# A change to a kernel

A Trainium2 kernel in Tile for eight cores. Each change is traced through the code before it is run; then its result is given, and at the end why.

## The inputs

From the reference program:

~~~python
kernel_name = 'mk_early_fusion_d1_tok_img768_r4_2d7279'
~~~

The reference program's inputs, by name, type and shape, before any split over the cores:

~~~text
x: bfloat16 [32, 3, 224, 224]
txt: bfloat16 [32, 77, 192]
L0_tok_W: bfloat16 [192, 768]
L0_tok_b: bfloat16 [192]
L0_ffn_fc1_w: bfloat16 [768, 192]
L0_ffn_fc1_b: bfloat16 [768]
L0_ffn_fc2_w: bfloat16 [192, 768]
L0_ffn_fc2_b: bfloat16 [192]
L0_ffn_gate_pair: bfloat16 [6, 2, 192]
L0_ffn_atom_in_w: bfloat16 [5, 768, 192]
L0_ffn_atom_in_b: bfloat16 [5, 768]
L0_ffn_atom_out_w: bfloat16 [5, 192, 768]
L0_ffn_atom_out_b: bfloat16 [5, 192]
L0_ffn_balance_bias: bfloat16 [6, 2]
~~~

## The kernel

This version passes the check below.

~~~python
from concourse import mybir, bass
from concourse.libnrt import PhysicalAddress, get_dma_mask_from_physical, logical_to_physical_core_id
BF = mybir.dt.bfloat16
F32 = mybir.dt.float32
ALU = mybir.AluOpType
AF = mybir.ActivationFunctionType
AX = mybir.AxisListType
EPS = 1e-5
NEG = -30000.0
SC = 1.0 / (192.0 ** 0.5)
ROWS = ("core_a", "core_b", "hbm")
def input_shard_spec():
    return {
        "x": (ROWS, None, None, None),
        "txt": (ROWS, None, None),
        "L0_ffn_atom_in_w": (None, ROWS, None),
        "L0_ffn_atom_in_b": (None, ROWS),
        "L0_ffn_atom_out_w": (None, None, ROWS),
    }
def kernel(tc, ins, outs):
    nc = tc.nc
    x, txt, out = ins["x"], ins["txt"], outs[0]
    tokW, tokb = ins["L0_tok_W"], ins["L0_tok_b"]
    fc1w, fc1b = ins["L0_ffn_fc1_w"], ins["L0_ffn_fc1_b"]
    fc2w, fc2b = ins["L0_ffn_fc2_w"], ins["L0_ffn_fc2_b"]
    gate, ainw, ainb = ins["L0_ffn_gate_pair"], ins["L0_ffn_atom_in_w"], ins["L0_ffn_atom_in_b"]
    aoutw, aoutb, balb = ins["L0_ffn_atom_out_w"], ins["L0_ffn_atom_out_b"], ins["L0_ffn_balance_bias"]
    land2 = nc.dram_tensor("land_t", [8, 68, 192], BF)
    GROUPS = [list(range(8))]
    with (
        tc.sbuf_pool(name="sb", bufs=1) as sb,
        tc.sbuf_pool(name="wk", bufs=3) as wk,
        tc.psum_pool(name="ps", bufs=8) as pp,
    ):
        def psum(shape, dtype=F32):
            return pp.tile(shape, dtype, name="pst", tag="ps")
        V, A, G, T = nc.vector, nc.scalar, nc.gpsimd, nc.tensor
        lands = [sb.tile([128, 8, 2, 192], BF, name=f"land{b}") for b in range(4)]
        PE, ACT, DVE, POOL, SP = mybir.EngineType.PE, mybir.EngineType.Activation, mybir.EngineType.DVE, mybir.EngineType.Pool, mybir.EngineType.SP
        ones = sb.tile([128, 128], BF, name="ones")
        V.memset(ones[:], 1.0)
        ident = sb.tile([128, 128], BF, name="ident")
        V.memset(ident[:], 0.0)
        wsb = sb.tile([96, 2, 2048], BF, name="wsb")
        xc = sb.tile([48, 4, 96], BF, name="xc")
        txtb = sb.tile([125, 2, 192], BF, name="txtb")
        xs = sb.tile([112, 2, 4096], BF, name="xs")
        h_t2 = sb.tile([128, 192], BF, name="h_t2")
        gt = sb.tile([24, 2, 192], BF, name="gt")
        bb = sb.tile([24, 2], BF, name="bb")
        ain_s = sb.tile([96, 992], BF, name="ain_s")
        aout_s = sb.tile([96, 992], BF, name="aout_s")
        ainT = sb.tile([97, 992], BF, name="ainT")
        aoutT = sb.tile([97, 5, 192], BF, name="aoutT")
        fc1s = sb.tile([128, 1184], BF, name="fc1s")
        fc2s = sb.tile([96, 2, 768], BF, name="fc2s")
        fc1T = sb.tile([97, 2, 768], BF, name="fc1T")
        fc2T = sb.tile([128, 6, 192], BF, name="fc2T")
        b2bc = sb.tile([128, 192], BF, name="b2bc")
        V.memset(xs[:, :, 3136:4096], 0.0)
        nc.sync.dma_start(out=wsb[:, :, 0:768], in_=tokW.rearrange("(k p) f -> p k f", p=96))
        for c in range(3):
            nc.scalar.dma_start(out=xc[16 * c:16 * c + 16], in_=x[:, c, 0:16, 0:96].rearrange("b p w -> p b w"))
        def load_x(b):
            q, h = b // 2, b % 2
            for c in range(3):
                nc.sync.dma_start(
                    out=xs[64 * h + 16 * c:64 * h + 16 * c + 16, q, 0:3136].rearrange("p (h w) -> p h w", w=224),
                    in_=x[b, c].rearrange("(h p) w -> p h w", p=16))
        G.affine_select(out=ident[:], in_=ident[:], pattern=[[-1, 128]], compare_op=ALU.not_equal, fill=1.0, base=0, channel_multiplier=1)
        load_x(0)
        load_x(1)
        for h in range(2):
            nc.gpsimd.dma_start(out=txtb[64 * h:64 * h + 60], in_=txt[h:4:2, 0:60, :].rearrange("b t d -> t b d"))
        for h in range(2):
            nc.gpsimd.dma_start(out=txtb[64 * h + 60:64 * h + 61], in_=tokb[None, None, :].to_broadcast([1, 2, 192]))
        load_x(2)
        load_x(3)
        nc.sync.dma_start(out=h_t2[:], in_=txt[:, 45:77, :])
        nc.sync.dma_start(out=gt[:], in_=gate[None].to_broadcast([4, 6, 2, 192]))
        nc.sync.dma_start(out=bb[:], in_=balb[None].to_broadcast([4, 6, 2]))
        nc.sync.dma_start(out=fc1s[:, 0:1152], in_=fc1w.rearrange("(p i) d -> p (i d)", i=6))
        nc.sync.dma_start(out=fc2s[:], in_=fc2w.rearrange("(k p) h -> p k h", p=96))
        nc.sync.dma_start(out=fc1T[96:97, 1, :].rearrange("o (i p) -> o i p", i=6), in_=fc1b[None].rearrange("o (p i) -> o i p", i=6))
        nc.sync.dma_start(out=b2bc[:], in_=fc2b[None].to_broadcast([128, 192]))
        nc.sync.dma_start(out=ain_s[:, 0:960].rearrange("p (a d) -> p a d", a=5), in_=ainw.rearrange("a h d -> h a d"))
        nc.sync.dma_start(out=aout_s[:, 0:960].rearrange("p (a d) -> p a d", a=10), in_=aoutw.rearrange("a (k p) h -> p (a k) h", p=96))
        G.memset(ainT[96:97, :], 0.0)
        nc.sync.dma_start(out=ainT[96:97, 0:960].rearrange("p (a k d) -> p a k d", a=5, k=2)[:, :, 1, :], in_=ainb[None])
        nc.sync.dma_start(out=aoutT[96:97], in_=aoutb[None])
        V.memset(wsb[:].rearrange("p k (a f) -> p k a f", a=2)[:, :, :, 768:1024].bitcast(F32), 0.0)
        for k in range(2):
            V.tensor_copy(wsb[:, k, 1024:1792], wsb[:, k, 0:768])
        e0 = sb.tile([128, 128], BF, name="e0")
        V.memset(e0[:], 0.0)
        for h in range(2):
            G.affine_select(out=e0[:], in_=e0[:], pattern=[[0, 128]], compare_op=ALU.not_equal, fill=1.0, base=-60 - 64 * h, channel_multiplier=1)
        zero = sb.tile([128, 128], BF, name="zero")
        V.memset(zero[:], 0.0)
        mR = sb.tile([128, 128], BF, name="mR")
        G.affine_select(out=mR[:], in_=zero[:], pattern=[[-1, 128]], compare_op=ALU.is_ge, fill=NEG, base=0, channel_multiplier=1)
        def sub_mask(name, P, blk, nb, lo=0):
            t = sb.tile([P, P], BF, name=name)
            G.affine_select(out=t[:].rearrange("p (b n) -> p b n", b=nb), in_=mR[0:P, 0:P].rearrange("p (b n) -> p b n", b=nb),
                            pattern=[[blk, nb], [0, blk]], compare_op=ALU.is_ge, fill=NEG, base=blk - 1, channel_multiplier=-1)
            if lo:
                G.memset(t[:].rearrange("p (b n) -> p b n", b=nb)[:, :, 0:lo], NEG)
            return t
        mRc = sub_mask("mRc", 24, 6, 4)
        e1 = sb.tile([128, 128], BF, name="e1")
        V.memset(e1[:], 0.0)
        for h in range(2):
            G.affine_select(out=e1[:, 68:128], in_=e1[:, 68:128], pattern=[[1, 60]], compare_op=ALU.not_equal, fill=1.0, base=64 * h, channel_multiplier=-1)
            G.affine_select(out=e1[:, 0:68], in_=e1[:, 0:68], pattern=[[0, 68]], compare_op=ALU.not_equal, fill=1.0, base=-60 - 64 * h, channel_multiplier=1)
        mR2 = sub_mask("mR2", 128, 32, 4, 15)
        gsend = sb.tile([128, 4, 24], BF, name="gsend")
        V.memset(gsend[:], 0.0)
        hid = sb.tile([97, 384], BF, name="hid")
        yv = [sb.tile([128, 2, 224], BF, name=f"yv{b}") for b in range(4)]
        yvt = sb.tile([128, 224], BF, name="yvt")
        yvc = sb.tile([24, 194], BF, name="yvc")
        for b in range(4):
            V.memset(yv[b][:, :, 192:224], 0.0)
        V.memset(yvt[:, 192:224], 0.0)
        y2s = [sb.tile([128, 2, 224], BF, name=f"y2s{b}") for b in range(4)]
        y2st = sb.tile([128, 224], BF, name="y2st")
        for t in y2s:
            V.memset(t[:, :, 192:224], 0.0)
        V.memset(y2st[:, 192:224], 0.0)
        V.memset(ain_s[:, 960:992], 0.0)
        V.memset(aout_s[:, 960:992], 0.0)
        V.memset(fc1s[:, 1152:1184], 0.0)
        V.memset(ainT[0:96, 960:992], 0.0)
        y2T = [sb.tile([97, 2, 256], BF, name=f"y2T{b}") for b in range(4)]
        y2Tt = sb.tile([97, 2, 68], BF, name="y2Tt")
        sel = sb.tile([128, 68], BF, name="sel")
        G.tensor_copy(sel[:].rearrange("p (b n) -> p b n", b=4), ident[:].rearrange("p (b n) -> p b n", b=4)[:, :, 15:32])
        pl = sb.tile([128, 8, 2, 192], BF, name="pl")
        parts = sb.tile([128, 2, 192], BF, name="parts")
        ev = sb.tile([128, 4, 8, 24], BF, name="ev")
        WT = sb.tile([128, 16, 192], BF, name="WT")
        warm_in = sb.tile([128, 2], F32, name="warm_in")
        V.memset(warm_in[:], 0.0)
        nh = sb.tile([128, 2], F32, name="nh")
        V.memset(nh[:], -0.5)
        ph = sb.tile([128, 2], F32, name="ph")
        V.memset(ph[:], 0.5)
        def ln_rstd(srcs, P, n):
            st = wk.tile([128, n, 6], F32, name=f"st{n}")
            mv = wk.tile([128, n, 2], F32, name=f"mv{n}")
            rs = wk.tile([128, n, 1], F32, name=f"rs{n}")
            for j in range(n):
                V.bn_stats(st[:P, j], srcs[j])
            for j in range(n):
                V.bn_aggr(mv[:P, j], st[:P, j])
            V.tensor_scalar(rs[:P], mv[:P, :, 1:2], EPS, None, ALU.add)
            G.tensor_tensor(rs[:P], rs[:P], nh[:P, 0:n, None], ALU.pow)
            return mv, rs
        def normalize(dst, src, mv, rs, j, P):
            V.tensor_scalar(dst, src, mv[:P, j, 0:1], rs[:P, j], ALU.subtract, ALU.mult)
        def rowmax_neg(src, dst):
            V.tensor_reduce(dst, src, AX.X, ALU.max, negate=True)
        def warm():
            w = psum([128, 512])
            for _ in range(8):
                T.matmul(w[:].rearrange("p (a b) -> p a b", a=4), lhsT=ones[:], rhs=ones[:, None, :].to_broadcast([128, 4, 128]), start=True, stop=True)
            for t in (parts[:].rearrange("p a b -> p (a b)").rearrange("p (a b) -> p a b", b=128), pl[:].rearrange("p r a b -> p (r a b)").rearrange("p (a b) -> p a b", b=128)):
                A.copy(t, zero[:, None, :].to_broadcast([128, t.shape[1], 128]))
            A.activation(warm_in[:, 1:2], warm_in[:, 0:1], AF.Exp)
        def w_tok():
            for g in range(4):
                pw_ps = psum([128, 4, 192], BF)
                for u in range(4):
                    pw = 4 * g + u
                    for k in range(2):
                        T.transpose(pw_ps[:, u, 96 * k:96 * k + 96], wsb[:, k, pw:pw + 2033:16], ident[0:96, 0:96])
                (V.tensor_copy if g % 2 == 0 else A.copy)(WT[:, 4 * g:4 * g + 4, :], pw_ps[:])
        def w_fc1(k):
            p1 = psum([128, 6, 128], BF)
            for i in range(6):
                o = 192 * i + 96 * k
                T.transpose(p1[:, i, :], fc1s[:, o:o + 128], ident[:])
            A.copy(fc1T[0:96, k, :], p1[0:96].rearrange("p i c -> p (i c)"))
        def w_fc2(i0):
            p2 = psum([128, 3, 192], BF)
            for i in range(3):
                for k in range(2):
                    T.transpose(p2[:, i, 96 * k:96 * k + 96], fc2s[:, k, i0 + i:768:6], ident[0:96, 0:96])
            A.copy(fc2T[:, i0:i0 + 3, :], p2[:])
        def w_ain():
            p = psum([128, 10, 96], BF)
            for a in range(10):
                T.transpose(p[:, a, :], ain_s[:, 96 * a:96 * a + 128], ident[0:96, 0:96])
            A.copy(ainT[0:96, 0:960].rearrange("p (a d) -> p a d", a=10), p[0:96])
        def w_aout():
            p = psum([128, 10, 96], BF)
            for a in range(10):
                T.transpose(p[:, a, :], aout_s[:, 96 * a:96 * a + 128], ident[0:96, 0:96])
            A.copy(aoutT[0:96].rearrange("p a (k d) -> p (a k) d", k=2), p[0:96])
        C = {}
        def cls_tok():
            hp = psum([24, 192])
            for pw in range(16):
                T.matmul(hp[:], lhsT=xc[:, :, pw:96:16], rhs=WT[0:48, pw, :], start=(pw == 0), stop=False)
            T.matmul(hp[:], lhsT=e0[0:61, 0:24], rhs=txtb[0:61, 0, :], start=False, stop=True)
            hs_ = sb.tile([24, 192], F32, name="hc")
            V.tensor_copy(hs_[:], hp[:])
            C["ln"] = ln_rstd([hs_[:]], 24, 1)
            C["hs"] = hs_
        def cls_n():
            mv, rs = C["ln"]
            normalize(yvc[:, 0:192], C["hs"][:], mv, rs, 0, 24)
        def cls_gates():
            sq = sb.tile([24, 4], F32, name="sqc")
            junk = sb.tile([24, 192], F32, name="junkc")
            bd = sb.tile([24, 1], F32, name="bdc")
            V.scalar_tensor_tensor(junk[:], gt[:, 0, :], 1.0, gt[:, 0, :], ALU.mult, ALU.mult, accum_out=sq[:, 0:1])
            V.scalar_tensor_tensor(junk[:], gt[:, 1, :], 1.0, gt[:, 1, :], ALU.mult, ALU.mult, accum_out=sq[:, 1:2])
            G.tensor_tensor(sq[:, 0:2], sq[:, 0:2], ph[0:24, 0:2], ALU.pow)
            V.tensor_scalar(sq[:, 0:2], sq[:, 0:2], 1e-12, None, ALU.max)
            V.reciprocal(sq[:, 0:2], sq[:, 0:2])
            V.tensor_tensor(bd[:], bb[:, 0:1], bb[:, 1:2], ALU.subtract)
            C["sq"], C["junk"], C["bd"] = sq, junk, bd
            G.memset(hid[96:97], 0.125)
            for t in y2T + [y2Tt]:
                G.memset(t[96:97, 1, :], 1.0)
        def hot(n):
            w = psum([128, 512])
            for _ in range(n):
                T.matmul(w[:].rearrange("p (a b) -> p a b", a=4), lhsT=ones[:], rhs=ones[:, None, :].to_broadcast([128, 4, 128]), start=True, stop=True)
        def cls_T():
            pt = psum([96, 2, 24], BF)
            for k in range(2):
                T.transpose(pt[:, k, :], yvc[:, 96 * k:96 * k + 96], ident[0:24, 0:24])
            C["yT"] = sb.tile([96, 2, 24], BF, name="yTc")
            V.tensor_copy(C["yT"][:], pt[:])
        def cls_S():
            s = psum([24, 24])
            for k in range(2):
                T.matmul(s[:], lhsT=C["yT"][:, k, :], rhs=C["yT"][:, k, :], start=(k == 0), stop=False)
            T.matmul(s[:], lhsT=ident[0:24, 0:24], rhs=mRc[:], start=False, stop=True)
            nm = sb.tile([24, 1], F32, name="nmc")
            rowmax_neg(s[:], nm[:])
            V.tensor_scalar(nm[:], nm[:], SC, None, ALU.mult)
            C["s"], C["nm"] = s, nm
        def cls_E():
            C["P"] = sb.tile([24, 24], BF, name="Pc")
            C["rs"] = sb.tile([24, 1], F32, name="rsc")
            A.activation(C["P"][:], C["s"][:], AF.Exp, bias=C["nm"][:], scale=SC, accum_out=C["rs"][:])
        def cls_PT():
            pt = psum([24, 24], BF)
            T.transpose(pt[:], C["P"][:], ident[0:24, 0:24])
            C["PT"] = sb.tile([24, 24], BF, name="PTc")
            V.tensor_copy(C["PT"][:], pt[:])
            V.reciprocal(C["rs"][:], C["rs"][:])
        def cls_P():
            pv = psum([24, 192])
            T.matmul(pv[:], lhsT=C["PT"][:], rhs=yvc[:, 0:192], start=True, stop=True)
            h2 = sb.tile([24, 192], F32, name="h2c")
            V.scalar_tensor_tensor(h2[:], pv[:], C["rs"][:], C["hs"][:], ALU.mult, ALU.add)
            C["h2"] = h2
            C["ln"] = ln_rstd([h2[:]], 24, 1)
            C["h2b"] = sb.tile([24, 192], BF, name="h2cb")
            G.tensor_copy(C["h2b"][:], h2[:])
        def cls_n2():
            mv, rs = C["ln"]
            yf = sb.tile([24, 192], F32, name="yfc")
            normalize(yf[:], C["h2"][:], mv, rs, 0, 24)
            yx = sb.tile([24, 2, 98], BF, name="yxc")
            G.memset(yx[:, 1, 96:97], 1.0)
            G.memset(yx[:, 1, 97:98], 0.0)
            G.tensor_copy(yx[:, :, 0:96], yf[:].rearrange("p (k f) -> p k f", k=2))
            sq, junk = C["sq"], C["junk"]
            V.scalar_tensor_tensor(junk[:], yf[:], 1.0, yf[:], ALU.mult, ALU.mult, accum_out=sq[:, 2:3])
            G.tensor_tensor(sq[:, 2:3], sq[:, 2:3], ph[0:24, 0:1], ALU.pow)
            C["yx"], C["yf"] = yx, yf
        def cls_dots():
            dt = sb.tile([24, 2], F32, name="dtc")
            for r in range(2):
                V.scalar_tensor_tensor(C["junk"][:], C["yf"][:], 1.0, gt[:, r, :], ALU.mult, ALU.mult, accum_out=dt[:, r:r + 1])
            C["dt"] = dt
        def cls_g1():
            sq, dt = C["sq"], C["dt"]
            V.tensor_scalar(sq[:, 2:3], sq[:, 2:3], 1e-12, None, ALU.max)
            V.reciprocal(sq[:, 3:4], sq[:, 2:3])
            V.scalar_tensor_tensor(dt[:], dt[:], sq[:, 3:4], sq[:, 0:2], ALU.mult, ALU.mult)
            d = sb.tile([24, 4], F32, name="ddc")
            V.scalar_tensor_tensor(d[:, 0:1], dt[:, 0:1], C["bd"][:], dt[:, 1:2], ALU.add, ALU.subtract)
            V.scalar_tensor_tensor(d[:, 1:2], d[:, 0:1], -1.0, d[:, 0:1], ALU.mult, ALU.max)
            A.activation(d[:, 2:3], d[:, 1:2], AF.Tanh, scale=0.5)
            C["d"] = d
        def cls_g2():
            d = C["d"]
            V.tensor_scalar(d[:, 3:4], d[:, 2:3], 0.5, 0.5, ALU.mult, ALU.add)
            V.scalar_tensor_tensor(C["yx"][:, 0, 96:97], d[:, 0:1], 0.0, d[:, 3:4], ALU.is_ge, ALU.mult)
            V.scalar_tensor_tensor(C["yx"][:, 0, 97:98], d[:, 0:1], 0.0, d[:, 3:4], ALU.is_lt, ALU.mult)
        def cls_G():
            pt2 = psum([98, 4, 24], BF)
            for k in range(2):
                T.transpose(pt2[0:96, 2 + k, :], C["h2b"][:, 96 * k:96 * k + 96], ident[0:24, 0:24])
            for k in range(2):
                T.transpose(pt2[0:98, k, :], C["yx"][:, k, :], ident[0:24, 0:24])
            V.tensor_copy(gsend[0:98, 0:2, :], pt2[0:98, 0:2, :])
            V.tensor_copy(gsend[0:96, 2:4, :], pt2[0:96, 2:4, :])
        yT = [sb.tile([96, 2, 2, 256], BF, name=f"yTq{q}") for q in range(2)]
        yTt = sb.tile([96, 2, 128], BF, name="yTt")
        hs = [sb.tile([128, 2, 192], F32, name=f"hs{b}") for b in range(4)]
        h2 = [sb.tile([128, 2, 192], F32, name=f"h2_{b}") for b in range(4)]
        h2b = [sb.tile([128, 2, 192], BF, name=f"h2b_{b}") for b in range(4)]
        h2t = sb.tile([128, 192], F32, name="h2t")
        h2bt = sb.tile([128, 192], BF, name="h2bt")
        S = {}
        def tok(q, j):
            t0, m = ((0, 128), (128, 68))[j]
            hp = [psum([128, 192]) for _ in range(2)]
            for h in range(2):
                T.matmul(hp[h][:], lhsT=(e0, e1)[j][64 * h:64 * h + 61, :], rhs=txtb[64 * h:64 * h + 61, q, :], start=True, stop=False, tile_position=(64 * h, 0))
            for pw in range(16):
                for h in range(2):
                    s0 = t0 * 16 + pw
                    mm = 128
                    T.matmul(hp[h][0:mm, :],
                             lhsT=xs[64 * h:64 * h + 48, q, s0:(t0 + mm) * 16:16],
                             rhs=WT[64 * h:64 * h + 48, pw, :],
                             start=False, stop=(pw == 15), tile_position=(64 * h, 0))
            for h in range(2):
                A.copy(hs[2 * q + h][:, j, :], hp[h][:])
            S["ln", q, j] = ln_rstd([hp[0][:], hp[1][:]], 128, 2)
        def tok_n(q, j):
            mv, rs = S["ln", q, j]
            for h in range(2):
                normalize(yv[2 * q + h][:, j, 0:192], hs[2 * q + h][:, j, :], mv, rs, h, 128)
        def attn_T(q, j):
            pt = psum([128, 2, 2, 128], BF)
            for h in range(2):
                for k in range(2):
                    T.transpose(pt[:, k, h, :], yv[2 * q + h][:, j, 96 * k:96 * k + 128], ident[:])
            A.copy(yT[q][:, :, :, 128 * j:128 * j + 128], pt[0:96])
        def attn_S(b):
            y = yT[b // 2][:, :, b % 2, :]
            s = psum([128, 384])
            T.matmul(s[:, 0:128], lhsT=ident[:], rhs=mR[:], start=True, stop=False)
            for k in range(2):
                T.matmul(s[:, 0:128], lhsT=y[:, k, 0:128], rhs=y[:, k, 0:128], start=False, stop=(k == 1))
            T.matmul(s[:, 128:384], lhsT=y[:, 0, 128:256], rhs=y[:, 0, :], start=True, stop=False)
            T.matmul(s[:, 256:384], lhsT=ident[:], rhs=mR[:], start=False, stop=False)
            T.matmul(s[:, 128:384], lhsT=y[:, 1, 128:256], rhs=y[:, 1, :], start=False, stop=True)
            nm = wk.tile([128, 2], F32, name="nm")
            rowmax_neg(s[:, 0:128], nm[:, 0:1])
            rowmax_neg(s[:, 128:384], nm[:, 1:2])
            V.tensor_scalar(nm[:], nm[:], SC, None, ALU.mult)
            S[b] = (s, nm)
        def attn_E(b):
            s, nm = S[b]
            P = wk.tile([128, 384], BF, name="P")
            rs = wk.tile([128, 2], F32, name="rsum")
            A.activation(P[:, 0:128], s[:, 0:128], AF.Exp, bias=nm[:, 0:1], scale=SC, accum_out=rs[:, 0:1])
            A.activation(P[:, 128:384], s[:, 128:384], AF.Exp, bias=nm[:, 1:2], scale=SC, accum_out=rs[:, 1:2])
            S[b] = (P, rs)
        def attn_PT(b):
            P, rs = S[b]
            pt = psum([128, 3, 128], BF)
            for i in range(3):
                T.transpose(pt[:, i, :], P[:, 128 * i:128 * i + 128], ident[:])
            PT = wk.tile([128, 3, 128], BF, name="PT")
            A.copy(PT[:], pt[:])
            S[b] = (PT, rs)
        def attn_P(b):
            PT, rs = S[b]
            pv = psum([128, 2, 192])
            T.matmul(pv[:, 0, :], lhsT=PT[:, 0, :], rhs=yv[b][:, 0, 0:192], start=True, stop=True)
            for i in range(2):
                T.matmul(pv[:, 1, :], lhsT=PT[:, 1 + i, :], rhs=yv[b][:, i, 0:192], start=(i == 0), stop=(i == 1))
            V.reciprocal(rs[:], rs[:])
            for j in range(2):
                V.scalar_tensor_tensor(h2[b][:, j, :], pv[:, j, :], rs[:, j:j + 1], hs[b][:, j, :], ALU.mult, ALU.add)
            S["ln", b] = ln_rstd([h2[b][:, 0, :], h2[b][:, 1, :]], 128, 2)
        def attn_n(b):
            mv, rs = S["ln", b]
            for j in range(2):
                normalize(y2s[b][:, j, 0:192], h2[b][:, j, :], mv, rs, j, 128)
            G.tensor_tensor(h2b[b][:], h2[b][:], b2bc[:, None, :].to_broadcast([128, 2, 192]), ALU.add)
        def attn_Y(b):
            y2 = y2s[b]
            pt = psum([128, 2, 256], BF)
            for j in range(2):
                for k in range(2):
                    T.transpose(pt[:, k, 128 * j:128 * j + 128], y2[:, j, 96 * k:96 * k + 128], ident[:])
            A.copy(y2T[b][0:96], pt[0:96])
        def t2_pre():
            S["ln", "t"] = ln_rstd([h_t2[:]], 128, 1)
        def t2_n():
            mv, rs = S["ln", "t"]
            normalize(yvt[:, 0:192], h_t2[:], mv, rs, 0, 128)
        def t2_T():
            pt = psum([128, 2, 128], BF)
            for k in range(2):
                T.transpose(pt[:, k, :], yvt[:, 96 * k:96 * k + 128], ident[:])
            V.tensor_copy(yTt[:], pt[0:96])
        def t2_S():
            s = psum([128, 384])
            for k in range(2):
                T.matmul(s[:, 256:384], lhsT=yTt[:, k, :], rhs=yTt[:, k, :], start=(k == 0), stop=False)
            T.matmul(s[:, 256:384], lhsT=ident[:], rhs=mR2[:], start=False, stop=True)
            for k in range(2):
                for b in range(4):
                    T.matmul(s[32 * b:32 * b + 32, 0:256], lhsT=yTt[:, k, 32 * b:32 * b + 32], rhs=yT[b // 2][:, k, b % 2, :],
                             start=(k == 0), stop=(k == 1), tile_position=(0, 32 * b))
            nm = wk.tile([128, 2], F32, name="nm")
            rowmax_neg(s[:], nm[:, 0:1])
            V.tensor_scalar(nm[:, 0:1], nm[:, 0:1], SC, None, ALU.mult)
            S["t"] = (s, nm)
        def t2_E():
            s, nm = S["t"]
            P = wk.tile([128, 384], BF, name="P")
            rs = wk.tile([128, 2], F32, name="rsum")
            A.activation(P[:], s[:], AF.Exp, bias=nm[:, 0:1], scale=SC, accum_out=rs[:, 0:1])
            S["t"] = (P, rs)
        def t2_PT():
            P, rs = S["t"]
            pt = psum([128, 3, 128], BF)
            for i in range(3):
                T.transpose(pt[:, i, :], P[:, 128 * i:128 * i + 128], ident[:])
            PT = wk.tile([128, 3, 128], BF, name="PT")
            A.copy(PT[:], pt[:])
            S["t"] = (PT, rs)
        def t2_P():
            PT, rs = S["t"]
            pv = psum([128, 192])
            T.matmul(pv[:], lhsT=PT[:, 2, :], rhs=yvt[:, 0:192], start=True, stop=False)
            for tt in range(2):
                for b in range(4):
                    T.matmul(pv[32 * b:32 * b + 32, :], lhsT=PT[:, tt, 32 * b:32 * b + 32], rhs=yv[b][:, tt, 0:192],
                             start=False, stop=(tt == 1), tile_position=(0, 32 * b))
            V.reciprocal(rs[:, 0:1], rs[:, 0:1])
            V.scalar_tensor_tensor(h2t[:], pv[:], rs[:, 0:1], h_t2[:], ALU.mult, ALU.add)
            S["ln", "t"] = ln_rstd([h2t[:]], 128, 1)
        def t2_n2():
            mv, rs = S["ln", "t"]
            normalize(y2st[:, 0:192], h2t[:], mv, rs, 0, 128)
            G.tensor_tensor(h2bt[:], h2t[:], b2bc[:], ALU.add)
        def t2_Y():
            y2 = y2st
            pt = psum([128, 2, 128], BF)
            for k in range(2):
                T.transpose(pt[:, k, :], y2[:, 96 * k:96 * k + 128], ident[:])
            for k in range(2):
                A.copy(y2Tt[0:96, k, :].rearrange("p (b n) -> p b n", b=4), pt[0:96, k, :].rearrange("p (b n) -> p b n", b=4)[:, :, 15:32])
        ob = [sb.tile([128, 2, 192], BF, name=f"ob{b}") for b in range(4)]
        ob2 = sb.tile([68, 192], BF, name="obt")
        def ffn1(b):
            N, yy = (256, y2T[b]) if b != "t" else (68, y2Tt)
            g = wk.tile([128, 6, N], BF, name="gt" if b == "t" else "gm")
            per = min(6, 512 // N)
            for i0 in range(0, 6, per):
                f = psum([128, per, N])
                for i in range(per):
                    for k in range(2):
                        K = 96 + k
                        T.matmul(f[:, i, :], lhsT=fc1T[0:K, k, 128 * (i0 + i):128 * (i0 + i) + 128], rhs=yy[0:K, k, :], start=(k == 0), stop=(k == 1))
                A.activation(g[:, i0:i0 + per, :], f[:], AF.Gelu)
            S["g", b] = g
        def ffn2(b):
            g = S["g", b]
            if b == "t":
                o = psum([68, 192])
                T.matmul(o[:], lhsT=sel[:], rhs=h2bt[:], start=True, stop=False)
                for i in range(6):
                    T.matmul(o[:], lhsT=g[:, i, :], rhs=fc2T[:, i, :], start=False, stop=(i == 5))
                V.tensor_copy(ob2[:], o[:])
                return
            o = psum([128, 2, 192])
            for j in range(2):
                for tt in range(2):
                    T.matmul(o[64 * tt:64 * tt + 64, j, :], lhsT=ident[:, j:j + 127:2], rhs=h2b[b][:, tt, :], start=True, stop=False, tile_position=(0, 64 * tt))
                for i in range(6):
                    T.matmul(o[:, j, :], lhsT=g[:, i, j:j + 255:2], rhs=fc2T[:, i, :], start=False, stop=(i == 5))
            (A.copy if b % 2 else V.tensor_copy)(ob[b][:], o[:])
        def experts():
            tw = psum([128, 2, 2])
            evt = ev[:].rearrange("p k r (b n) -> p k (r b) n", n=6)
            for n in range(6):
                p0 = 32 * (n % 4)
                T.matmul(tw[p0:p0 + 32, n // 4, :], lhsT=evt[:, 0, :, n], rhs=ident[:, 96:98], start=True, stop=True, tile_position=(0, p0))
            ws = sb.tile([128, 2, 2], F32, name="ws")
            V.tensor_copy(ws[:, 0, :], tw[:, 0, :])
            V.tensor_copy(ws[0:64, 1, :], tw[0:64, 1, :])
            hp = psum([128, 384])
            sets = [(0, slice(0, 2), 0), (1, slice(2, 4), 64), (2, slice(4, 6), 128), (3, slice(0, 5, 2), 192), (4, slice(1, 6, 2), 288)]
            for a, sl, o in sets:
                n = 64 if a < 3 else 96
                for k in range(2):
                    K = 96 + k
                    T.matmul(hp[:, o:o + n], lhsT=ainT[0:K, 192 * a + 96 * k:192 * a + 96 * k + 128], rhs=evt[0:K, k, :, sl].rearrange("p i n -> p n i"), start=(k == 0), stop=(k == 1))
            A.activation(hid[0:96], hp[0:96], AF.Gelu)
            C["ws"] = ws
        def experts2():
            ws = C["ws"]
            pA = psum([128, 2, 192])
            pB = psum([64, 2, 192])
            for n in range(6):
                left = n // 2
                right = 3 + n % 2
                lcol = left * 64 + (n % 2) * 32
                rcol = 192 + (n % 2) * 96 + (n // 2) * 32
                tgt = pA if n < 4 else pB
                p0 = 32 * (n % 4)
                for r, (col, dst) in enumerate(((lcol, right), (rcol, left))):
                    T.matmul(tgt[p0:p0 + 32, r, :], lhsT=hid[0:97, col:col + 32], rhs=aoutT[0:97, dst, :], start=True, stop=True, tile_position=(0, p0))
            for t, (pt, P) in enumerate(((pA, 128), (pB, 64))):
                tmp = sb.tile([128, 192], F32, name=f"ext{t}")
                V.tensor_scalar(tmp[0:P], pt[0:P, 0, :], ws[0:P, t, 0:1], None, ALU.mult)
                V.scalar_tensor_tensor(parts[0:P, t, :], pt[0:P, 1, :], ws[0:P, t, 1:2], tmp[0:P], ALU.mult, ALU.add)
        def fin():
            f = psum([128, 2, 192])
            evt = ev[:].rearrange("p k r (b n) -> p k (r b) n", n=6)
            ff = f[:].rearrange("p a b -> p (a b)")
            T.matmul(ff, lhsT=ident[:], rhs=parts[:].rearrange("p a b -> p (a b)"), start=True, stop=False)
            for n in range(6):
                p0 = 32 * (n % 4)
                for k in range(2):
                    T.matmul(f[p0:p0 + 32, n // 4, 96 * k:96 * k + 96], lhsT=evt[0:96, 2 + k, :, n], rhs=ident[0:96, 0:96], start=False, stop=False, tile_position=(0, p0))
            for r in range(1, 8):
                T.matmul(ff, lhsT=ident[:], rhs=pl[:, r].rearrange("p a b -> p (a b)"), start=False, stop=(r == 7))
            fo = sb.tile([128, 2, 192], BF, name="fo")
            V.tensor_copy(fo[:, 0, :], f[:, 0, :])
            V.tensor_copy(fo[0:64, 1, :], f[0:64, 1, :])
            nc.sync.dma_start(out=out[:, 0:4, :].rearrange("i n d -> n i d"), in_=fo[:, 0, :])
            nc.sync.dma_start(out=out[:, 4:6, :].rearrange("i n d -> n i d"), in_=fo[0:64, 1, :])
        with tc.collective(replica_groups=GROUPS, shared_outs=[ev[:], pl[:]] + [l[:] for l in lands] + [land2[:]], sems=7) as cc:
            def to_rank0(sem, pairs, acq, stores, own=()):
                for arm in tc.SwitchCoreId([POOL, SP], n=128):
                    me = arm.logical % 8
                    base = arm.logical - me
                    def ph_(r):
                        return logical_to_physical_core_id(base + r, arm.node_id_4, trn_type="TRN2")
                    tgt = ph_(0)
                    if me:
                        pa = PhysicalAddress.from_phys(tgt, node_id=arm.node_id_4)
                        mask = get_dma_mask_from_physical(arm.pa.phys, tgt)
                        for dst, src in pairs(me):
                            cc.remote_dma(dst, src, remote_sem=sem, pid=pa.pnc, routing_id=pa.rid, dma_engine_mask=mask)
                    else:
                        for o, i in own:
                            nc.sync.dma_start(out=o, in_=i)
                        cc.wait_entry_barrier(synchronizes=acq)
                        tot = sum(bin(get_dma_mask_from_physical(ph_(r), tgt)).count("1") for r in range(1, 8))
                        cc.wait_inc(sem, tot * len(pairs(1)), acquire=acq)
                        for o, i in stores:
                            nc.sync.dma_start(out=o, in_=i)
            def bcast():
                inc = cc.remote_dma_broadcast_einops(ev[:], gsend[:], remote_sem=cc.sems[0], repeat="R p k f -> S p k R f")
                cc.wait_inc(cc.sems[0], inc, acquire=[ev[:]])
            def send_parts():
                to_rank0(cc.sems[1], lambda me: [(pl[:, me], parts[:])], [pl[:]], [])
            def send(b):
                if b == "t":
                    to_rank0(cc.sems[6], lambda me: [(land2[me], ob2[:])], [land2[:]],
                             [(out[4:32, 256:273, :].rearrange("b t d -> b (t d)"),
                               land2[1:8].rearrange("r (b t) d -> (r b) (t d)", b=4))],
                             [(out[0:4, 256:273, :], ob2[:])])
                    return
                to_rank0(cc.sems[2 + b],
                         lambda me: [(lands[b][:, me].rearrange("p a d -> p (a d)"), ob[b][:].rearrange("p a d -> p (a d)"))],
                         [lands[b][:]],
                         [(out[4 + b:32:4, 6:256, :].rearrange("r (p a) d -> p r (a d)", a=2), lands[b][3:128, 1:8].rearrange("p r a d -> p r (a d)"))],
                         [(out[b, 6:256, :].rearrange("(p a) d -> p (a d)", a=2), ob[b][3:128].rearrange("p a d -> p (a d)"))])
            with tc.manual_schedule(engines={PE, ACT, DVE}):
                warm()
                w_tok()
                hot(2)
                cls_tok()
                hot(2)
                cls_n()
                tok(0, 0)
                cls_T()
                t2_pre()
                tok(0, 1)
                tok_n(0, 0)
                cls_S()
                cls_E()
                tok(1, 0)
                t2_n()
                attn_T(0, 0)
                tok_n(0, 1)
                cls_PT()
                cls_gates()
                tok(1, 1)
                attn_T(0, 1)
                tok_n(1, 0)
                cls_P()
                attn_S(0)
                attn_T(1, 0)
                attn_E(0)
                tok_n(1, 1)
                attn_S(1)
                attn_T(1, 1)
                t2_T()
                attn_PT(0)
                attn_E(1)
                w_fc1(0)
                attn_S(2)
                attn_P(0)
                attn_PT(1)
                attn_S(3)
                attn_E(2)
                attn_P(1)
                w_fc1(1)
                attn_PT(2)
                attn_E(3)
                attn_n(0)
                t2_S()
                attn_P(2)
                attn_PT(3)
                attn_Y(0)
                attn_n(1)
                t2_E()
                w_fc2(0)
                attn_P(3)
                attn_Y(1)
                cls_n2()
                attn_n(2)
                t2_PT()
                w_fc2(3)
                ffn1(0)
                cls_dots()
                attn_Y(2)
                t2_P()
                attn_n(3)
                cls_g1()
                ffn1(1)
                t2_n2()
                ffn2(0)
                send(0)
                cls_g2()
                attn_Y(3)
                cls_G()
                bcast()
                ffn1(2)
                ffn2(1)
                send(1)
                t2_Y()
                w_ain()
                ffn1(3)
                w_aout()
                ffn2(2)
                send(2)
                experts()
                ffn1("t")
                experts2()
                send_parts()
                ffn2(3)
                send(3)
                ffn2("t")
                send("t")
                fin()
~~~

## The check

Each version is built for the chip and then run in the instruction-level simulator with its race detector on. The run must end, and the outputs must be finite and agree with the reference within bounds. A version can fail by a data race, a semaphore race, a deadlock, NaN or inf, wrong values, a read of memory that it has not written, or a refusal by the build. The simulator fills memory that was never written with NaN and refuses most reads of bytes that still belong to an earlier tile. Tile gives a tile its slot at its first write; tiles of one tag take their slots in the order in which the code first writes them, while other ready work may be reordered; a deadlock over slots is found when the kernel is built.

## Change 1, to the kernel above

~~~diff
--- before.py
+++ after.py
@@ -41,6 +41,7 @@
         V.memset(ones[:], 1.0)
         ident = sb.tile([128, 128], BF, name="ident")
         V.memset(ident[:], 0.0)
+        pl = sb.tile([128, 8, 2, 192], BF, name="pl")
         wsb = sb.tile([96, 2, 2048], BF, name="wsb")
         xc = sb.tile([48, 4, 96], BF, name="xc")
         txtb = sb.tile([125, 2, 192], BF, name="txtb")
@@ -61,21 +62,23 @@
         nc.sync.dma_start(out=wsb[:, :, 0:768], in_=tokW.rearrange("(k p) f -> p k f", p=96))
         for c in range(3):
             nc.scalar.dma_start(out=xc[16 * c:16 * c + 16], in_=x[:, c, 0:16, 0:96].rearrange("b p w -> p b w"))
-        def load_x(b):
+        def load_x(b, h0, h1, eng=nc.sync):
             q, h = b // 2, b % 2
             for c in range(3):
-                nc.sync.dma_start(
-                    out=xs[64 * h + 16 * c:64 * h + 16 * c + 16, q, 0:3136].rearrange("p (h w) -> p h w", w=224),
-                    in_=x[b, c].rearrange("(h p) w -> p h w", p=16))
+                eng.dma_start(
+                    out=xs[64 * h + 16 * c:64 * h + 16 * c + 16, q, 224 * h0:224 * h1].rearrange("p (h w) -> p h w", w=224),
+                    in_=x[b, c].rearrange("(h p) w -> p h w", p=16)[:, h0:h1, :])
         G.affine_select(out=ident[:], in_=ident[:], pattern=[[-1, 128]], compare_op=ALU.not_equal, fill=1.0, base=0, channel_multiplier=1)
-        load_x(0)
-        load_x(1)
+        load_x(0, 0, 10)
+        load_x(1, 0, 10, nc.scalar)
+        load_x(0, 10, 14)
+        load_x(1, 10, 14)
         for h in range(2):
             nc.gpsimd.dma_start(out=txtb[64 * h:64 * h + 60], in_=txt[h:4:2, 0:60, :].rearrange("b t d -> t b d"))
         for h in range(2):
             nc.gpsimd.dma_start(out=txtb[64 * h + 60:64 * h + 61], in_=tokb[None, None, :].to_broadcast([1, 2, 192]))
-        load_x(2)
-        load_x(3)
+        load_x(2, 0, 14)
+        load_x(3, 0, 14)
         nc.sync.dma_start(out=h_t2[:], in_=txt[:, 45:77, :])
         nc.sync.dma_start(out=gt[:], in_=gate[None].to_broadcast([4, 6, 2, 192]))
         nc.sync.dma_start(out=bb[:], in_=balb[None].to_broadcast([4, 6, 2]))
@@ -88,6 +91,7 @@
         G.memset(ainT[96:97, :], 0.0)
         nc.sync.dma_start(out=ainT[96:97, 0:960].rearrange("p (a k d) -> p a k d", a=5, k=2)[:, :, 1, :], in_=ainb[None])
         nc.sync.dma_start(out=aoutT[96:97], in_=aoutb[None])
+        V.memset(pl[:, 0:4].bitcast(F32), 0.0)
         V.memset(wsb[:].rearrange("p k (a f) -> p k a f", a=2)[:, :, :, 768:1024].bitcast(F32), 0.0)
         for k in range(2):
             V.tensor_copy(wsb[:, k, 1024:1792], wsb[:, k, 0:768])
@@ -135,7 +139,7 @@
         y2Tt = sb.tile([97, 2, 68], BF, name="y2Tt")
         sel = sb.tile([128, 68], BF, name="sel")
         G.tensor_copy(sel[:].rearrange("p (b n) -> p b n", b=4), ident[:].rearrange("p (b n) -> p b n", b=4)[:, :, 15:32])
-        pl = sb.tile([128, 8, 2, 192], BF, name="pl")
+        G.memset(pl[:, 4:8].bitcast(F32), 0.0)
         parts = sb.tile([128, 2, 192], BF, name="parts")
         ev = sb.tile([128, 4, 8, 24], BF, name="ev")
         WT = sb.tile([128, 16, 192], BF, name="WT")
@@ -164,8 +168,7 @@
             w = psum([128, 512])
             for _ in range(8):
                 T.matmul(w[:].rearrange("p (a b) -> p a b", a=4), lhsT=ones[:], rhs=ones[:, None, :].to_broadcast([128, 4, 128]), start=True, stop=True)
-            for t in (parts[:].rearrange("p a b -> p (a b)").rearrange("p (a b) -> p a b", b=128), pl[:].rearrange("p r a b -> p (r a b)").rearrange("p (a b) -> p a b", b=128)):
-                A.copy(t, zero[:, None, :].to_broadcast([128, t.shape[1], 128]))
+            A.copy(parts[:].rearrange("p a b -> p (a b)").rearrange("p (a b) -> p a b", b=128), zero[:, None, :].to_broadcast([128, 3, 128]))
             A.activation(warm_in[:, 1:2], warm_in[:, 0:1], AF.Exp)
         def w_tok():
             for g in range(4):
@@ -569,10 +572,9 @@
                 warm()
                 w_tok()
                 hot(2)
+                tok(0, 0)
                 cls_tok()
-                hot(2)
                 cls_n()
-                tok(0, 0)
                 cls_T()
                 t2_pre()
                 tok(0, 1)
~~~

### Trace

1. Hunks, in order.
 - `pl` (sb, [128,8,2,192] BF, 6144 bytes per partition) is declared earlier.
 - `load_x` takes `h0, h1, eng`. Images 0 and 1 are each loaded as rows 0 to 10 and rows 10 to 14; the first piece of image 1 goes on `nc.scalar`. Images 2 and 3 load as 0 to 14.
 - `V.memset(pl[:, 0:4].bitcast(F32), 0.0)` is added after the weight loads.
 - The old `pl` declaration becomes `G.memset(pl[:, 4:8].bitcast(F32), 0.0)`.
 - `warm()` keeps the ACT zero copy of `parts` and drops that of `pl`.
 - `tok(0, 0)` moves ahead of `cls_tok()`, and the second `hot(2)` goes, with its one tile of tag `ps`.

2. Declaration of `pl`. The sb pool has one slot per name, and the same set of names exists before and after. No tile grows, so the space total is unchanged. All uses of `pl` follow both the declaration and the memsets. This closes at once.

3. Ranges of `load_x`. `x[b, c]` is 224 by 224. `(h p) w -> p h w` with p=16 gives [16,14,224].
 - h0=0, h1=10: the destination is columns 0:2240, viewed as [16,10,224]; the source slice is [16,10,224].
 - h0=10, h1=14: columns 2240:3136, 896 = 4*224; the source is [16,4,224].
 - 0 to 14: columns 0:3136, the old form.

 For b=1, q=0 and h=1, so partitions are 64 to 79, 80 to 95 and 96 to 111, inside xs's 112. The pieces tile 0:3136 without overlap, and the zeroed tail starts at 3136. Every byte formerly loaded is still loaded once.

4. Does a reader of xs see a piece that has not landed? `tok(0, 0)` reads `xs[64h:64h+48, 0, pw:2048:16]`, with highest column 2047, below 2240, so the first piece supplies it all. `tok(0, 1)` reads columns 2048+pw up to 4095: 2048 to 2239 from piece one, 2240 to 3135 from piece two, 3136 on from the DVE memset. The Trainium skill's DMA page says DMAs on the same engines are not ordered and only the completion semaphore shows that data landed. Each piece is its own `dma_start` writing tracked tile bytes, and Tile gives the reader a wait on every overlapping writer, whichever queue issued it. The two issuing queues write disjoint partitions.

5. Is the ACT-issued load legal and free of a wait cycle? It is a plain copy, bf16 to bf16, and the xc loads already go from `nc.scalar`. It stands before the manual schedule and its destination has no earlier accessor at those bytes, so nothing later on ACT is needed for it. No cast or transpose is asked.

6. The memsets of `pl`. `pl[:, 0:4]` is [128,4,2,192] BF with a contiguous last dimension; as F32 it is [128,4,2,96], 3072 bytes. `pl[:, 4:8]` starts at byte 3072, a multiple of 4. Together they cover 0 to 6143. VectorE and GpSimd may both write SBUF. The old ACT copy had a [128,48,128] view, 6144 elements in bf16 for 12288 bytes. That disagrees with the 6144 bytes just stated.

7. Correction of bytes. 8*2*192 = 3072 elements, hence 6144 bytes; 3072/128 = 24, so the old view was [128,24,128]. The halves are 1536 elements, 3072 bytes each. Coverage is complete, as step 6 had it.

8. Who needs these zeros? `fin` multiplies `pl[:, r]` for r=1 to 7 on every core. On a core other than 0 nothing arrives in `pl`, so r=1 to 3 come from the DVE memset and r=4 to 7 from the Pool memset. Both precede `fin` in the traced code, and Tile orders PE behind each. On core 0 all of `pl[:, 1:8]` is then overwritten by peers. No NaN source is left.

9. Can core 0's memset land after a peer's remote write? Formerly the zeroing stood inside the `tc.collective` block; now both memsets stand before it, and `pl` is listed in `shared_outs`. A peer sends after `experts2()`, which reads `ev` and so needs core 0's broadcast. That broadcast needs `gsend`, filled by DVE in `cls_G`. DVE's queue is strict FIFO, and the `pl[:, 0:4]` memset is traced well before, but outside the manual schedule, so its place ahead is only likely. The Pool half is not on that DVE chain, and it too stands outside the manual schedule, so its order could shift. The write is, however, an access of a shared output traced before the collective opens, and the ready signals that peers wait for belong to that opening. How exactly the ready signal waits is not printed. The zeroing moved to the earlier side of that point, so nothing printed loosens the order. On core 0, `wait_inc(..., acquire=[pl[:]])` is also a later access of `pl` ordered behind both memsets.

10. `parts`. The kept copy views 384 elements as [128,3,128], and the broadcast of `zero` is [128,3,128], equal. `parts[64:128, 1]`, never written by `experts2`, stays zero, so `fin`'s full matmul reads written bytes.

11. Reordered `tok(0, 0)`. Its inputs are e0, txtb, xs and WT. WT groups 0 to 3 are all written in `w_tok()`, on DVE and ACT, before it. txtb rows 0:61 and 64:125 come from the gpsimd loads. Its rows of e0 are set by affine selects outside the block. All are produced without any PE work placed after it.

12. Slots of tag `ps`. First writes: warm 1, w_tok 2 to 5, hot 6, tok 7 and 8, cls_tok 9. The ninth needs one freed: the warm tile has only PE writers, done long before, and the w_tok tiles are freed by copies queued on DVE and ACT ahead of any work of tok. `cls_T` takes the tenth, again freed by those. tok's pair is freed by its own `A.copy` and `bn_stats`, neither waiting on cls work. The second `hot` had no reader, so no wait is lost with it.

13. DVE order is now tok bn_stats, its EPS add, then the cls copy, stats, add, normalize. The Pool pow of each follows its own add and feeds only `normalize`. No earlier DVE entry waits for a later one. wk tags: st2/mv2/rs2 have tok(0,0), tok(0,1), tok_n(0,0), tok(1,0), tok_n(0,1): at most two live of three. st1 keeps its order, cls then t2_pre.

14. Does tok before cls alter results? The groups hold separate PSUM tiles, each a bank, and each begins with start=True over its full used width. `hs[0]`, `hs[1]` and the cls tiles are distinct. `cls_n` still follows `cls_tok`, and `tok_n(0, 0)` still follows `tok(0, 0)`.

15. Weighing. Ranges, zero coverage, slots and engine legality all close. The riskiest new access is `G.memset(pl[:, 4:8]...)` on core 0 against peers' `remote_dma` into `pl[:, me]`. It is closed by its place before `tc.collective(... shared_outs=[ev[:], pl[:]] ...)`, where the old zeroing came after it. The forecast is a pass, with small doubt left on that ordering.

Verdict before the run: it passes the check (chance of passing: 88 in 100).

### Result

The version passed the check.

## Why change 1 passed

A near version read memory that it had not written, or went out of bounds:

~~~text
concourse.bass_interp.WorkerFailure: Worker process crashed during simulation: 2 (exit code 1), 3 (exit code 1), 4 (exit code 1), 5 (exit code 1), 6 (exit code 1), 7 (exit code 1), 8 (exit code 1)
Worker 2 raised RuntimeError: Attempt to read data for sbuf tensor pl_244 (id: 53) accessed memory that's uninitialized
(The other workers' errors are in this exception's `raised`, and on stderr.)
~~~

From that version to this one:

~~~diff
--- before.py
+++ after.py
@@ -42,4 +42,5 @@
         ident = sb.tile([128, 128], BF, name="ident")
         V.memset(ident[:], 0.0)
+        pl = sb.tile([128, 8, 2, 192], BF, name="pl")
         wsb = sb.tile([96, 2, 2048], BF, name="wsb")
         xc = sb.tile([48, 4, 96], BF, name="xc")
@@ -91,4 +92,5 @@
         nc.sync.dma_start(out=ainT[96:97, 0:960].rearrange("p (a k d) -> p a k d", a=5, k=2)[:, :, 1, :], in_=ainb[None])
         nc.sync.dma_start(out=aoutT[96:97], in_=aoutb[None])
+        V.memset(pl[:, 0:4].bitcast(F32), 0.0)
         V.memset(wsb[:].rearrange("p k (a f) -> p k a f", a=2)[:, :, :, 768:1024].bitcast(F32), 0.0)
         for k in range(2):
@@ -138,5 +140,5 @@
         sel = sb.tile([128, 68], BF, name="sel")
         G.tensor_copy(sel[:].rearrange("p (b n) -> p b n", b=4), ident[:].rearrange("p (b n) -> p b n", b=4)[:, :, 15:32])
-        pl = sb.tile([128, 8, 2, 192], BF, name="pl")
+        G.memset(pl[:, 4:8].bitcast(F32), 0.0)
         parts = sb.tile([128, 2, 192], BF, name="parts")
         ev = sb.tile([128, 4, 8, 24], BF, name="ev")
~~~

The fragile place is `pl` once `warm()` stops zeroing it. `fin` runs on every core and multiplies `pl[:, r]` for r from 1 to 7, while `to_rank0` sends only to rank 0 (`if me:` sends, `else:` receives). On the other seven cores no peer ever fills `pl`, so local zeros are its only content. `V.memset(pl[:, 0:4].bitcast(F32), 0.0)` and `G.memset(pl[:, 4:8].bitcast(F32), 0.0)` supply them: two halves of 1536 bf16 elements, 3072 bytes each, 6144 together, the whole tile.

The near version lacks exactly those two memsets; the earlier declaration of `pl` writes nothing. Its message names `pl_244` as uninitialized, and the crashed workers are 2 to 8, seven of eight. That fits ranks 1 to 7 reading unwritten bytes, with rank 0 covered by `pl[:, me]` from its seven peers; the message does not name the reading instruction, but `fin`'s matmul is the only read of `pl` in the code. The rule comes from the check and the message: a version can fail by a read of memory that it has not written, as in this matmul of `pl`.

On rank 0 the memsets must also precede the peers' writes. Both are traced before `tc.collective(... shared_outs=[ev[:], pl[:]] ...)`, and the run reported no race.

The trace in hindsight. The forecast was right. Step 8 decided it: on cores other than 0 "nothing arrives in `pl`", and the two memsets cover r=1 to 7.

Step 6 was false in "6144 elements in bf16 for 12288 bytes": the old view is [128,24,128], 3072 elements, 6144 bytes. Step 7 corrected it.

Step 4 was false in "The two issuing queues write disjoint partitions": `load_x(1, 0, 10, nc.scalar)` and `load_x(1, 10, 14)` on `nc.sync` both write partitions 64 to 111 of `xs`. What keeps them apart is the columns, 0:2240 and 2240:3136.

Step 9 was loose in saying that `experts2()` reads `ev`: it reads `hid` and `ws`, which `experts()` makes from `ev`, so the dependence on the broadcast still holds.

Step 12 holds: the second `hot` had no reader, and without its tile each tile of tag `ps` from `cls_T` on is first written one place earlier in the order. Its "tok 7 and 8, cls_tok 9" is right for the new order.

Step 9 rested partly on an unprinted line, how the ready signal waits. The pass settles that doubt for the detector; a chip run is not run.

To carry over. When a zero fill of a landing buffer is moved or dropped, check the cores that receive nothing yet still read it: some local write must cover every byte they read, and on the receiving core it must precede the peers' sends.
